# A change to a kernel

A Trainium2 kernel in Tile for eight cores. Each change is traced through the code before it is run; then its result is given, and at the end why.

## The reference

~~~python
import numpy as np
import jax
import jax.numpy as jnp
def _softmax(x, axis=-1):
    return jax.nn.softmax(x, axis=axis)
def _gelu(x):
    return jax.nn.gelu(x, approximate=True)
def _silu(x):
    return jax.nn.silu(x)
def _sigmoid(x):
    return jax.nn.sigmoid(x)
def _layernorm(x, axis=-1, eps=1e-05):
    m = jnp.mean(x, axis=axis, keepdims=True)
    v = jnp.var(x, axis=axis, keepdims=True)
    return (x - m) / jnp.sqrt(v + eps)
def _scatter_add(tgt, idx, src, axis=0):
    return tgt.at[idx].add(src)
def _segment_sum(src, seg, n):
    return jax.ops.segment_sum(src, seg, n)
kernel_name = 'mk_rec_standalone_d1_rec_r8_8570af'
def setup_float32(seed: int=0):
    np.random.seed(seed)
    _w = jnp.asarray
    def _rec_inputs():
        import jax
        import jax.numpy as jnp
        _rk = jax.random.key(0)
        r_x = -0.000611745 + 1.00059 * jax.random.normal(jax.random.fold_in(_rk, 1), (512, 39, 32), jnp.float32)
        return r_x
    r_x = _rec_inputs()
    def _L0_rec_setup():
        import jax, jax.numpy as jnp
        import numpy as np
        LAYER_SIZE = [200, 200, 200]
        SPLIT_HALF = True
        key = jax.random.key(0)
        ks = jax.random.split(key, 8)
        B, F0, D = (256, 39, 32)
        field_nums = [F0]
        for i, s in enumerate(LAYER_SIZE):
            field_nums.append(s // 2 if SPLIT_HALF and i != len(LAYER_SIZE) - 1 else s)
        inp = {'x': jax.random.normal(ks[0], (B, F0, D), dtype=jnp.float32)}
        for i, s in enumerate(LAYER_SIZE):
            fan_in = field_nums[i] * F0
            scale = float(np.sqrt(6.0 / (fan_in + s)))
            inp[f'W{i}'] = jax.random.uniform(ks[1 + i], (fan_in, s), dtype=jnp.float32, minval=-scale, maxval=scale)
            inp[f'b{i}'] = jnp.zeros((s,), dtype=jnp.float32)
        return inp
    _L0_rec_all = _L0_rec_setup()
    _L0_rec_in = {k: v for k, v in _L0_rec_all.items() if k in ('W0', 'W1', 'W2', 'b0', 'b1', 'b2')}
    del _L0_rec_all
    return {'r_x': r_x, 'L0_rec_W0': _L0_rec_in['W0'], 'L0_rec_W1': _L0_rec_in['W1'], 'L0_rec_W2': _L0_rec_in['W2'], 'L0_rec_b0': _L0_rec_in['b0'], 'L0_rec_b1': _L0_rec_in['b1'], 'L0_rec_b2': _L0_rec_in['b2']}
def reference_float32(r_x, L0_rec_W0, L0_rec_W1, L0_rec_W2, L0_rec_b0, L0_rec_b1, L0_rec_b2):
    import jax
    import jax.numpy as jnp
    def _L0_rec_ref(x, W0, W1, W2, b0, b1, b2):
        import jax, jax.numpy as jnp
        import numpy as np
        LAYER_SIZE = [200, 200, 200]
        SPLIT_HALF = True
        Ws = [W0, W1, W2]
        bs = [b0, b1, b2]
        B, F0, D = x.shape
        hidden = x
        finals = []
        n_layers = len(LAYER_SIZE)
        for i in range(n_layers):
            z = jnp.einsum('bmd,bnd->bmnd', x, hidden).reshape(B, -1, D)
            cur = jnp.einsum('bcd,co->bod', z, Ws[i]) + bs[i][None, :, None]
            cur = jax.nn.relu(cur)
            if SPLIT_HALF and i != n_layers - 1:
                half = LAYER_SIZE[i] // 2
                hidden, direct = (cur[:, :half, :], cur[:, half:, :])
            else:
                direct = cur
                hidden = cur
            finals.append(direct)
        result = jnp.concatenate(finals, axis=1)
        return jnp.sum(result, axis=-1)
    y = _L0_rec_ref(r_x, L0_rec_W0, L0_rec_W1, L0_rec_W2, L0_rec_b0, L0_rec_b1, L0_rec_b2)
    return y
_drawn_inputs = setup_float32
def setup_float32(seed=0):
    import zlib
    import numpy as np
    out = dict(_drawn_inputs(seed))
    spreads = {'L0_rec_b0': (0.0, 0.1), 'L0_rec_b1': (0.0, 0.1), 'L0_rec_b2': (0.0, 0.1)}
    factors = {}
    for name, (base, spread) in spreads.items():
        noise = np.random.default_rng([zlib.crc32(name.encode()), seed]).standard_normal(out[name].shape)
        drawn = base * np.exp(spread * noise) if base else spread * noise
        out[name] = jnp.asarray(drawn.astype(out[name].dtype))
    for name, factor in factors.items():
        out[name] = (out[name] * factor).astype(out[name].dtype)
    return out
def setup_inputs():
    return {k: jnp.asarray(v).astype(jnp.bfloat16) for k, v in setup_float32(0).items()}
def reference(**inputs):
    out = reference_float32(**{k: v.astype(jnp.float32) for k, v in inputs.items()})
    return jax.tree.map(lambda v: v.astype(jnp.bfloat16), out)
~~~

## The kernel

This version passes the check below.

~~~python
from contextlib import ExitStack
import concourse.bass as bass
from concourse import mybir
from concourse.masks import make_identity
BF = mybir.dt.bfloat16
F32 = mybir.dt.float32
MUL = mybir.AluOpType.mult
RELU = mybir.ActivationFunctionType.Relu
NB = 64
T = 512
NG = 4
F = 39
SUB = T // 128
def input_shard_spec():
    return {"r_x": (("core_a", "core_b", "hbm"), None, None)}
def kernel(tc, ins, outs):
    nc = tc.nc
    x, out = ins["r_x"], outs[0]
    W = [ins["L0_rec_W0"], ins["L0_rec_W1"], ins["L0_rec_W2"]]
    B = [ins["L0_rec_b0"], ins["L0_rec_b1"], ins["L0_rec_b2"]]
    xd = nc.dram_tensor("xd", [40, NB * 32], BF)
    hd = [[nc.dram_tensor(f"hd{l}_{g}", [100, T], BF) for g in range(NG)] for l in range(2)]
    with ExitStack() as es:
        con = es.enter_context(tc.tile_pool(name="con", bufs=1))
        zp = es.enter_context(tc.tile_pool(name="zp", bufs=6))
        wk = es.enter_context(tc.tile_pool(name="wk", bufs=4))
        pa = es.enter_context(tc.tile_pool(name="pa", bufs=4, space=bass.MemoryType.PSUM))
        pt = es.enter_context(tc.tile_pool(name="pt", bufs=2, space=bass.MemoryType.PSUM))
        po = es.enter_context(tc.tile_pool(name="po", bufs=1, space=bass.MemoryType.PSUM))
        ident = con.tile([128, 128], BF, name="ident")
        ones4 = con.tile([128, 124], BF, name="ones4")
        XB = con.tile([128, NB * 32], BF, name="XB")
        XA = con.tile([128, 13, NB * 32], BF, name="XA")
        X = con.tile([128, 8, NB * 32], BF, name="X")
        W0 = con.tile([128, 13, 200], BF, name="W0")
        WL = [con.tile([128, 8, 4, 200], BF, name=f"WL{l}") for l in range(2)]
        H = [con.tile([128, 4, T], BF, name=f"H{i}") for i in range(3)]
        osum = po.tile([64, 400], F32, name="osum")
        make_identity(nc, ident[:])
        nc.gpsimd.memset(ones4[:], 0.0)
        for c in range(4):
            nc.gpsimd.memset(ones4[32 * c:32 * c + 32, 60 + c:61 + c], 1.0)
        nc.gpsimd.memset(XB[96:128, :], 1.0)
        nc.gpsimd.memset(XA[96:128, 0, :], 1.0)
        nc.gpsimd.memset(X[96:128, 7, :], 1.0)
        for i in range(3):
            nc.gpsimd.memset(H[i][96:128, :, :], 1.0)
        for l in range(2):
            nc.gpsimd.memset(WL[l][96:128, 7, :, :], 0.0)
        nc.sync.dma_start(xd[0:F, :].rearrange("m (b d) -> m b d", d=32), x.rearrange("b m d -> m b d"))
        def load_XA(t0, t1):
            for mm in range(3):
                nc.sync.dma_start(XB[F * mm:F * mm + F, t0:t1], xd[0:F, t0:t1])
            for mm in range(3):
                nc.sync.dma_start(
                    XA[F * mm:F * mm + F, :, t0:t1],
                    xd[mm:F:3, t0:t1].rearrange("c (o t) -> o c t", o=1).to_broadcast([F, 13, t1 - t0]))
        def load_X(t0, t1):
            for r in range(5):
                nj = 8 if r < 4 else 7
                nc.sync.dma_start(
                    X[25 * r:25 * r + 25, 0:nj, t0:t1],
                    xd[r:F:5, t0:t1].rearrange("c (o t) -> o c t", o=1).to_broadcast([25, nj, t1 - t0]))
        def load_W(l, j0, j1):
            w = W[l + 1]
            for j in range(j0, j1):
                nr = 5 if j < 7 else 4
                nc.scalar.dma_start(
                    WL[l][0:25 * nr, j, :, :],
                    w[500 * j:500 * j + 100 * nr, :].rearrange("(p i) o -> p i o", i=4))
            if j1 == 8:
                nc.scalar.dma_start(WL[l][125:126, 7, 3, :], B[l + 1].rearrange("(a o) -> a o", a=1))
        nc.scalar.dma_start(W0[0:117, :, :], W[0].rearrange("(k p) o -> p k o", p=117))
        nc.scalar.dma_start(W0[117:118, 0, :], B[0].rearrange("(a o) -> a o", a=1))
        load_XA(0, T)
        load_XA(T, 2 * T)
        load_X(0, T)
        load_W(0, 0, 8)
        load_XA(2 * T, 4 * T)
        load_X(T, 4 * T)
        load_W(1, 0, 8)
        first = [True]
        def accs():
            return [pa.tile([128, 2, 200], F32, name="acc", tag="acc") for _ in range(SUB // 2)]
        def mm4(acc, ztile, K, wap, k, nk):
            for s in range(SUB):
                nc.tensor.matmul(
                    acc[s // 2][:, s % 2, :], ztile[0:K, s * 128:(s + 1) * 128], wap,
                    start=(k == 0 and s % 2 == 0), stop=(k == nk - 1), skip_group_check=True)
        def finish(l, g, acc, last):
            rr = []
            for a in range(SUB // 2):
                r = wk.tile([128, 2, 200], BF, name="r", tag="r")
                nc.scalar.activation(r[:], acc[a][:], RELU)
                rr.append(r)
            if l < 2:
                tp = pt.tile([128, T], BF, name="tp", tag="tp")
                for s in range(SUB):
                    nc.tensor.transpose(tp[0:100, s * 128:(s + 1) * 128], rr[s // 2][:, s % 2, 0:100], ident[:])
                ht = wk.tile([128, T], BF, name="ht", tag="ht")
                nc.scalar.activation(ht[0:100, :], tp[0:100, :], mybir.ActivationFunctionType.Copy)
                nc.sync.dma_start(hd[l][g][:, :], ht[0:100, :])
            lo, w = (100, 100) if l < 2 else (0, 200)
            for s in range(SUB):
                gs = g * SUB + s
                nc.tensor.matmul(
                    osum[:, 100 * l:100 * l + w], ones4[:, 60 - 4 * gs:124 - 4 * gs],
                    rr[s // 2][:, s % 2, lo:200], start=first[0], stop=(last and s == SUB - 1),
                    skip_group_check=True)
                first[0] = False
            if l < 2:
                Hb = H[hcnt[0] % 3]
                hcnt[0] += 1
                for r in range(5):
                    nc.sync.dma_start(Hb[25 * r:25 * r + 25, :, :], hd[l][g].rearrange("(q i) t -> q i t", i=4))
                hcur[(l, g)] = Hb
        hcnt = [0]
        hcur = {}
        def layer0(g):
            acc = accs()
            t0 = g * T
            for c in range(13):
                z = zp.tile([128, T], BF, name="z0", tag="z0")
                K = 118 if c == 0 else 117
                nc.vector.tensor_tensor(z[0:K, :], XA[0:K, c, t0:t0 + T], XB[0:K, t0:t0 + T], MUL)
                mm4(acc, z, K, W0[0:K, c, :], c, 13)
            finish(0, g, acc, False)
        def layer(l, g):
            acc = accs()
            t0 = g * T
            Hb = hcur[(l - 1, g)]
            for j in range(8):
                P = 125 if j < 7 else 126
                z = zp.tile([128, 4, T], BF, name="z", tag="z")
                nc.vector.tensor_tensor(
                    z[0:P], X[0:P, j:j + 1, t0:t0 + T].to_broadcast([P, 4, T]), Hb[0:P], MUL)
                for i in range(4):
                    K = 125 if j < 7 else (100 if i < 3 else 126)
                    mm4(acc, z[:, i, :], K, WL[l - 1][0:K, j, i, :], 4 * j + i, 32)
            finish(l, g, acc, l == 2 and g == NG - 1)
        order = [(0, 0), (0, 1), (1, 0), (0, 2), (1, 1), (2, 0), (0, 3), (1, 2), (2, 1), (1, 3), (2, 2), (2, 3)]
        for l, g in order:
            if l == 0:
                layer0(g)
            else:
                layer(l, g)
        mine = con.tile([64, 400], BF, name="mine")
        every = con.tile([64, 8, 400], BF, name="every")
        nc.vector.tensor_copy(mine[:], osum[:])
        with tc.collective(replica_groups=[list(range(8))], shared_outs=[every[:]], sems=1) as cc:
            (recv,) = cc.sems
            inc = cc.remote_dma_broadcast_einops(every[:], mine[:], remote_sem=recv, repeat="R p f -> S p R f")
            cc.wait_inc(recv, inc, acquire=[every[:]])
        nc.sync.dma_start(out.rearrange("(r p) f -> p r f", r=8), every[:])
~~~

## The check

Each version is built for the chip and then run in the instruction-level simulator with its race detector on. The run must end, and the outputs must be finite and agree with the reference within bounds. A version can fail by a data race, a semaphore race, a deadlock, NaN or inf, wrong values, a read of memory that it has not written, or a refusal by the build. The simulator fills memory that was never written with NaN and refuses most reads of bytes that still belong to an earlier tile. Tile gives a tile its slot at its first write; tiles of one tag take their slots in the order in which the code first writes them, while other ready work may be reordered; a deadlock over slots is found when the kernel is built.

## Change 1, to the kernel above

~~~diff
--- before.py
+++ after.py
@@ -1,83 +1,134 @@
 from contextlib import ExitStack
+import ml_dtypes
+import numpy as np
 import concourse.bass as bass
 from concourse import mybir
 from concourse.masks import make_identity
 BF = mybir.dt.bfloat16
 F32 = mybir.dt.float32
 MUL = mybir.AluOpType.mult
+ADD = mybir.AluOpType.add
 RELU = mybir.ActivationFunctionType.Relu
+COPY = mybir.ActivationFunctionType.Copy
 NB = 64
 T = 512
 NG = 4
 F = 39
 SUB = T // 128
+NSEL = 2
 def input_shard_spec():
     return {"r_x": (("core_a", "core_b", "hbm"), None, None)}
+def l0_tables():
+    sel = np.zeros((F, 7, 117), np.float32)
+    msk = np.zeros((117, 20), np.float32)
+    for p in range(117):
+        mm, n = divmod(p, F)
+        pi = n // 3
+        for t in range(7):
+            ina = t <= pi <= t + 6
+            c = t if ina else (7 + t if t < 6 else 7 + pi)
+            sel[3 * c + mm, t, p] = 1.0
+            v = 0.5 if c == pi else 1.0
+            if ina:
+                msk[p, t] = v
+            elif t < 6:
+                msk[p, 7 + t] = v
+            else:
+                msk[p, 13 + pi] = v
+    return sel.reshape(F, 7 * 117).astype(ml_dtypes.bfloat16), msk
 def kernel(tc, ins, outs):
     nc = tc.nc
     x, out = ins["r_x"], outs[0]
     W = [ins["L0_rec_W0"], ins["L0_rec_W1"], ins["L0_rec_W2"]]
     B = [ins["L0_rec_b0"], ins["L0_rec_b1"], ins["L0_rec_b2"]]
-    xd = nc.dram_tensor("xd", [40, NB * 32], BF)
+    NT_ = NB * 32
+    xd = nc.dram_tensor("xd", [40, NT_], BF)
     hd = [[nc.dram_tensor(f"hd{l}_{g}", [100, T], BF) for g in range(NG)] for l in range(2)]
+    sel_np, msk_np = l0_tables()
+    selc = nc.inline_tensor(sel_np, "selc")
+    mskc = nc.inline_tensor(msk_np, "mskc")
     with ExitStack() as es:
         con = es.enter_context(tc.tile_pool(name="con", bufs=1))
         zp = es.enter_context(tc.tile_pool(name="zp", bufs=6))
+        z0p = es.enter_context(tc.tile_pool(name="z0p", bufs=8))
         wk = es.enter_context(tc.tile_pool(name="wk", bufs=4))
         pa = es.enter_context(tc.tile_pool(name="pa", bufs=4, space=bass.MemoryType.PSUM))
-        pt = es.enter_context(tc.tile_pool(name="pt", bufs=2, space=bass.MemoryType.PSUM))
+        pt = es.enter_context(tc.tile_pool(name="pt", bufs=3, space=bass.MemoryType.PSUM))
         po = es.enter_context(tc.tile_pool(name="po", bufs=1, space=bass.MemoryType.PSUM))
         ident = con.tile([128, 128], BF, name="ident")
         ones4 = con.tile([128, 124], BF, name="ones4")
-        XB = con.tile([128, NB * 32], BF, name="XB")
-        XA = con.tile([128, 13, NB * 32], BF, name="XA")
-        X = con.tile([128, 8, NB * 32], BF, name="X")
-        W0 = con.tile([128, 13, 200], BF, name="W0")
+        sel = con.tile([F, 7 * 117], BF, name="sel")
+        msk = con.tile([117, 20], F32, name="msk")
+        XA = con.tile([128, NT_], BF, name="XA")
+        XA0 = con.tile([128, NSEL * T], BF, name="XA0")
+        XB = con.tile([128, 7, NT_ - NSEL * T], BF, name="XB")
+        X = con.tile([128, 8, NT_], BF, name="X")
+        WN = con.tile([117, 13, 200], BF, name="WN")
+        WT = con.tile([117, 13, 200], BF, name="WT")
+        WE = con.tile([117, 6, 200], BF, name="WE")
+        W0 = con.tile([128, 7, 200], BF, name="W0")
         WL = [con.tile([128, 8, 4, 200], BF, name=f"WL{l}") for l in range(2)]
-        H = [con.tile([128, 4, T], BF, name=f"H{i}") for i in range(3)]
+        H = [con.tile([128, 4, T], BF, name=f"H{i}") for i in range(5)]
         osum = po.tile([64, 400], F32, name="osum")
+        tg = NSEL * T
+        nbg = tg // 32
+        for mm in range(3):
+            nc.sync.dma_start(XA0[F * mm:F * mm + F, :].rearrange("m (b d) -> m b d", d=32),
+                              x[0:nbg].rearrange("b m d -> m b d"))
+        nc.scalar.dma_start(sel[:], selc[:, :])
+        nc.scalar.dma_start(msk[:], mskc[:, :])
+        w0 = W[0].rearrange("(c p) o -> p c o", p=117)
+        w0t = W[0].rearrange("(n c m) o -> m n c o", n=F, m=3)
+        for c0, c1 in ((0, 3), (7, 10), (3, 7), (10, 13)):
+            nc.sync.dma_start(WN[:, c0:c1, :], w0[:, c0:c1, :])
+            for mm in range(3):
+                (nc.scalar if mm < 2 else nc.sync).dma_start(WT[F * mm:F * mm + F, c0:c1, :], w0t[mm, :, c0:c1, :])
+        nc.scalar.dma_start(W0[117:118, 0, :], B[0].rearrange("(a o) -> a o", a=1))
         make_identity(nc, ident[:])
         nc.gpsimd.memset(ones4[:], 0.0)
         for c in range(4):
             nc.gpsimd.memset(ones4[32 * c:32 * c + 32, 60 + c:61 + c], 1.0)
-        nc.gpsimd.memset(XB[96:128, :], 1.0)
-        nc.gpsimd.memset(XA[96:128, 0, :], 1.0)
-        nc.gpsimd.memset(X[96:128, 7, :], 1.0)
-        for i in range(3):
+        for i in range(5):
             nc.gpsimd.memset(H[i][96:128, :, :], 1.0)
         for l in range(2):
             nc.gpsimd.memset(WL[l][96:128, 7, :, :], 0.0)
+        nc.gpsimd.memset(XA[96:128, tg:], 1.0)
+        nc.gpsimd.memset(XB[96:128, 0, :], 1.0)
+        nc.gpsimd.memset(X[96:128, 7, :], 1.0)
         nc.sync.dma_start(xd[0:F, :].rearrange("m (b d) -> m b d", d=32), x.rearrange("b m d -> m b d"))
-        def load_XA(t0, t1):
-            for mm in range(3):
-                nc.sync.dma_start(XB[F * mm:F * mm + F, t0:t1], xd[0:F, t0:t1])
-            for mm in range(3):
-                nc.sync.dma_start(
-                    XA[F * mm:F * mm + F, :, t0:t1],
-                    xd[mm:F:3, t0:t1].rearrange("c (o t) -> o c t", o=1).to_broadcast([F, 13, t1 - t0]))
+        def bc(ap, n, reps):
+            return ap.rearrange("c (o t) -> o c t", o=1).to_broadcast([n, ap.shape[0], ap.shape[1]])
         def load_X(t0, t1):
             for r in range(5):
                 nj = 8 if r < 4 else 7
-                nc.sync.dma_start(
-                    X[25 * r:25 * r + 25, 0:nj, t0:t1],
-                    xd[r:F:5, t0:t1].rearrange("c (o t) -> o c t", o=1).to_broadcast([25, nj, t1 - t0]))
+                nc.sync.dma_start(X[25 * r:25 * r + 25, 0:nj, t0:t1], bc(xd[r:F:5, t0:t1], 25, nj))
         def load_W(l, j0, j1):
             w = W[l + 1]
             for j in range(j0, j1):
                 nr = 5 if j < 7 else 4
-                nc.scalar.dma_start(
+                nc.sync.dma_start(
                     WL[l][0:25 * nr, j, :, :],
                     w[500 * j:500 * j + 100 * nr, :].rearrange("(p i) o -> p i o", i=4))
             if j1 == 8:
-                nc.scalar.dma_start(WL[l][125:126, 7, 3, :], B[l + 1].rearrange("(a o) -> a o", a=1))
-        nc.scalar.dma_start(W0[0:117, :, :], W[0].rearrange("(k p) o -> p k o", p=117))
-        nc.scalar.dma_start(W0[117:118, 0, :], B[0].rearrange("(a o) -> a o", a=1))
-        load_XA(0, T)
-        load_XA(T, 2 * T)
+                nc.sync.dma_start(WL[l][125:126, 7, 3, :], B[l + 1].rearrange("(a o) -> a o", a=1))
+        def load_XB():
+            t0 = tg
+            for mm in range(3):
+                nc.sync.dma_start(XA[F * mm:F * mm + F, t0:], xd[0:F, t0:])
+                nc.sync.dma_start(XB[F * mm:F * mm + F, 0:6, :], bc(xd[21 + mm:F:3, t0:], F, 6))
+            for mm in range(3):
+                for t in range(7):
+                    nc.sync.dma_start(
+                        XB[F * mm + 3 * t:F * mm + 3 * t + 21, t, :],
+                        xd[3 * t + mm:3 * t + mm + 1, t0:].to_broadcast([21, NT_ - t0]))
+                nc.sync.dma_start(
+                    XB[F * mm:F * mm + 18, 6, :],
+                    xd[21 + mm:F:3, t0:].rearrange("c (o t) -> c o t", o=1).to_broadcast([6, 3, NT_ - t0]))
         load_X(0, T)
         load_W(0, 0, 8)
-        load_XA(2 * T, 4 * T)
-        load_X(T, 4 * T)
+        load_XB()
+        load_X(T, 2 * T)
+        load_X(2 * T, 4 * T)
         load_W(1, 0, 8)
         first = [True]
         def accs():
@@ -87,6 +138,8 @@
                 nc.tensor.matmul(
                     acc[s // 2][:, s % 2, :], ztile[0:K, s * 128:(s + 1) * 128], wap,
                     start=(k == 0 and s % 2 == 0), stop=(k == nk - 1), skip_group_check=True)
+        hcnt = [0]
+        hcur = {}
         def finish(l, g, acc, last):
             rr = []
             for a in range(SUB // 2):
@@ -98,7 +151,7 @@
                 for s in range(SUB):
                     nc.tensor.transpose(tp[0:100, s * 128:(s + 1) * 128], rr[s // 2][:, s % 2, 0:100], ident[:])
                 ht = wk.tile([128, T], BF, name="ht", tag="ht")
-                nc.scalar.activation(ht[0:100, :], tp[0:100, :], mybir.ActivationFunctionType.Copy)
+                nc.scalar.activation(ht[0:100, :], tp[0:100, :], COPY)
                 nc.sync.dma_start(hd[l][g][:, :], ht[0:100, :])
             lo, w = (100, 100) if l < 2 else (0, 200)
             for s in range(SUB):
@@ -109,21 +162,43 @@
                     skip_group_check=True)
                 first[0] = False
             if l < 2:
-                Hb = H[hcnt[0] % 3]
+                Hb = H[hcnt[0] % 5]
                 hcnt[0] += 1
                 for r in range(5):
                     nc.sync.dma_start(Hb[25 * r:25 * r + 25, :, :], hd[l][g].rearrange("(q i) t -> q i t", i=4))
                 hcur[(l, g)] = Hb
-        hcnt = [0]
-        hcur = {}
-        def layer0(g):
+        def z_sel(g):
+            zs = []
+            for t in range(7):
+                ps = pt.tile([128, T], F32, name="ps", tag="tp")
+                nc.tensor.matmul(ps[0:117, :], sel[:, 117 * t:117 * t + 117], XA0[0:F, g * T:(g + 1) * T],
+                                 start=True, stop=True)
+                z = z0p.tile([128, T], BF, name="z0", tag="z0")
+                if t == 0:
+                    nc.vector.memset(z[96:128, :], 1.0)
+                nc.vector.tensor_tensor(z[0:117, :], XA0[0:117, g * T:(g + 1) * T], ps[0:117, :], MUL)
+                zs.append(z)
+            return zs
+        def fold():
+            for c0, c1 in ((0, 3), (7, 10), (3, 7), (10, 13)):
+                nc.vector.tensor_tensor(WN[:, c0:c1, :], WN[:, c0:c1, :], WT[:, c0:c1, :], ADD)
+            for t in range(7):
+                nc.scalar.activation(WE[:, t, :] if t < 6 else W0[0:117, 6, :], WN[:, t, :], COPY, scale=msk[:, t:t + 1])
+            for t in range(6):
+                nc.vector.scalar_tensor_tensor(W0[0:117, t, :], WN[:, 7 + t, :], msk[:, 7 + t:8 + t], WE[:, t, :], MUL, ADD)
+            for t in range(6):
+                nc.vector.scalar_tensor_tensor(W0[0:117, 6, :], WN[:, 7 + t, :], msk[:, 13 + t:14 + t], W0[0:117, 6, :], MUL, ADD)
+        def layer0(g, zs=None):
             acc = accs()
-            t0 = g * T
-            for c in range(13):
-                z = zp.tile([128, T], BF, name="z0", tag="z0")
+            t0 = (g - NSEL) * T
+            for c in range(7):
                 K = 118 if c == 0 else 117
-                nc.vector.tensor_tensor(z[0:K, :], XA[0:K, c, t0:t0 + T], XB[0:K, t0:t0 + T], MUL)
-                mm4(acc, z, K, W0[0:K, c, :], c, 13)
+                if zs is not None:
+                    z = zs[c]
+                else:
+                    z = z0p.tile([128, T], BF, name="z0", tag="z0")
+                    nc.vector.tensor_tensor(z[0:K, :], XB[0:K, c, t0:t0 + T], XA[0:K, g * T:(g + 1) * T], MUL)
+                mm4(acc, z, K, W0[0:K, c, :], c, 7)
             finish(0, g, acc, False)
         def layer(l, g):
             acc = accs()
@@ -138,7 +213,11 @@
                     K = 125 if j < 7 else (100 if i < 3 else 126)
                     mm4(acc, z[:, i, :], K, WL[l - 1][0:K, j, i, :], 4 * j + i, 32)
             finish(l, g, acc, l == 2 and g == NG - 1)
-        order = [(0, 0), (0, 1), (1, 0), (0, 2), (1, 1), (2, 0), (0, 3), (1, 2), (2, 1), (1, 3), (2, 2), (2, 3)]
+        zs = z_sel(0)
+        fold()
+        layer0(0, zs)
+        layer0(1, z_sel(1))
+        order = [(0, 2), (0, 3), (1, 0), (1, 1), (2, 0), (1, 2), (2, 1), (1, 3), (2, 2), (2, 3)]
         for l, g in order:
             if l == 0:
                 layer0(g)
~~~

### Trace

1. The diff in order.
 - `l0_tables`, `selc`, `mskc`: constant tables [39, 819] and [117, 20].
 - Pools: new `z0p` (8 bufs). `pt` goes from 2 to 3 bufs, its tag "tp" shared by `tp` and `ps`.
 - Tiles: new `sel`, `msk`, `XA0`, `WN`, `WT`, `WE`. `XA` and `XB` swap roles, `W0` shrinks to 7 chunks, `H` grows to five.
 - Loads: `XA0`, tables, `WN`, `WT` and the bias. `load_XA` is replaced by `load_XB`, and `load_W` moves to the sync queue.
 - `z_sel`, `fold`, a 7-chunk `layer0`, a new order and `hcnt[0] % 5`.

2. Tables. With p = 39*mm + n and pi = n//3, chunk t picks block c. For t=0, pi 0..6 take c=0 and pi 7..12 take c=7. For t=3, pi 3..9 take c=3 and the rest take c=10. For t=6, pi 6..12 take c=6 and pi 0..5 take c=7+pi, so at most 12. Is every unordered block pair covered once? For c=0..6 the differences pi-c are 0..6. For c=7..12 they are 0..12-c, then -c..-8 from t<6 and -7 from t=6, which modulo 13 completes 0..6. Each pair of different blocks appears once, and the diagonal carries 0.5. The mask columns reach 13+5=18, inside 20. This closes.

3. Fold. `WN[p,c]` is row (3c+mm)*39+n. `w0t`, from `"(n c m) o -> m n c o"`, gives row n*39+3c+mm, its transpose. The column ranges 0-3, 7-10, 3-7, 10-13 cover all thirteen. `W0[0:117, t, :]` becomes WN[7+t]*msk[7+t] + WE[t]. Chunk 6 starts as WN[6]*msk[6] and gains WN[7+t]*msk[13+t] for t=0..5, matching step 2. `scale=msk[:, t:t+1]` is a per-partition scale, which the Trainium skill's ScalarE page allows for ACTIVATE. Row 117 of chunk 0 comes from the bias DMA, and no fold write reaches it.

4. `z_sel`. The matmul contracts 39 rows of `sel` with `XA0[0:F, ...]` and fills 512 fp32 columns of `ps`, exactly one bank. Row p of the result is x[3c+mm], and `XA0` row p is x[n]. The tensor_tensor has one PSUM and one SBUF input, which VectorE may take. Is row 117 written for K=118? `nc.vector.memset(z[96:128, :], 1.0)` precedes the product over rows 0..116, so row 117 holds 1.

5. Slots. `z_sel(0)` holds seven of eight z0 slots. `layer0(0, zs)` reads them all before `z_sel(1)` is traced. The ninth first write waits on a matmul already issued, and that matmul depends on `fold`, which needs no z0 slot. PSUM banks are 4 + 3 + 1 = 8. The "tp" tiles each end at a VectorE or ScalarE read that needs no later "tp" tile. No cycle is found.

6. Space in bytes per partition. Constants: 256+248+1638+80+4096+2048+14336+32768+5200+5200+2400+2800+25600+20480+800+6400 = 124350. Pools: zp 24576, z0p 8192, wk 3200+4096. The sum is 164414, well under about 208 KiB.

7. `load_XB`, first part, mm=0. `bc(xd[21 + mm:F:3, t0:], F, 6)` takes rows 21,24,...,36, six rows. Rearranged they have shape [1, 6, 1024], broadcast to [39, 6, 1024]: only the size-1 dim grows. The destination `XB[0:39, 0:6, :]` agrees. For mm=2 the rows are 23..38, also six.

8. Second part. For t=0, mm=0, `xd[0:1, t0:].to_broadcast([21, NT_ - t0])` is [1,1024] to [21,1024], landing on rows 0..20. For t=6 it lands on rows 18..38. Both agree with the tables, since pi t..t+6 is n 3t..3t+20.

9. Third part: `xd[21 + mm:F:3, t0:].rearrange("c (o t) -> c o t", o=1).to_broadcast([6, 3, NT_ - t0])`. The slice is [6, 1024]. The pattern puts c first, so the operand is [6, 1, 1024]. The target is [6, 3, 1024]. Dim 0 stays 6. Dim 1 goes from 1 to 3.
 Does the intent match it? Rows n=0..17 need x[21+mm+3*(n//3)], each row three times. That calls for [6, 1, 1024] widened in the middle, i.e. `c o t`. Every other `to_broadcast` in the file widens a size-1 dim only, as in `X[0:P, j:j + 1, ...]`. This expression is the likely place of a refusal, on the first trip, mm=0, while the kernel is traced.

10. Could it be accepted? If dim 1 held the features and dim 0 the repeats, row n would receive x[21+mm+3*(n%3)]. At n=3 that is x[21] rather than x[24], and layer 0 of groups 2 and 3 would be wrong. Nothing printed shows the builder checking this shape, so wrong values remain a lesser possibility.

11. Remaining places. `XA[96:128, tg:]` and `XB[96:128, 0, :]` are set to 1 before the loads, so row 117 yields the bias. `layer0(2)` reads XB columns 0..511 and XA columns 1024..1535, both loaded. H with five buffers: the sixth use returns to H[0] after its reader (1,0), and the tracked dependency orders the write. In `load_X`, r=4 gives seven rows for nj=7, as needed.

12. Weighing. Tables, fold, slots and space all close. The likely fault is step 9: the broadcast to [6, 3, 1024] in `load_XB`. It is met on every schedule, before any instruction runs. The forecast is a refusal while the kernel is built, with wrong values the alternative should such a broadcast be let through.

Verdict before the run: the build refuses it (chance of passing: 6 in 100).

### Result

The version passed the check.

## Why change 1 passed

A near version gave wrong values:

~~~text
AssertionError: relative error 2.639929e-01 > 2e-2
assert 0.2639928765741523 < 0.02
~~~

From that version to this one:

~~~diff
--- before.py
+++ after.py
@@ -69,5 +69,5 @@
         W0 = con.tile([128, 7, 200], BF, name="W0")
         WL = [con.tile([128, 8, 4, 200], BF, name=f"WL{l}") for l in range(2)]
-        H = [con.tile([128, 4, T], BF, name=f"H{i}") for i in range(3)]
+        H = [con.tile([128, 4, T], BF, name=f"H{i}") for i in range(5)]
         osum = po.tile([64, 400], F32, name="osum")
         tg = NSEL * T
@@ -89,5 +89,5 @@
         for c in range(4):
             nc.gpsimd.memset(ones4[32 * c:32 * c + 32, 60 + c:61 + c], 1.0)
-        for i in range(3):
+        for i in range(5):
             nc.gpsimd.memset(H[i][96:128, :, :], 1.0)
         for l in range(2):
@@ -163,5 +163,5 @@
                 first[0] = False
             if l < 2:
-                Hb = H[hcnt[0] % 3]
+                Hb = H[hcnt[0] % 5]
                 hcnt[0] += 1
                 for r in range(5):
~~~

The place that could most easily have broken is the rotation of the H buffers. The new code runs all four layer-0 groups, two by direct calls and two from `order`, before `layer(1, 0)`, so four results are live together. `Hb = H[hcnt[0] % 5]` gives (0,0) to (0,3) H[0] to H[3], and (1,0) H[4]. The sixth use, (1,1), returns to H[0], whose reader (1,0) stands earlier in the code. (1,2) then takes H[1] after (1,1) read it, and (1,3) takes H[2] after (1,2) read it.

The near version has `H[hcnt[0] % 3]`. There (0,3) is the fourth use and overwrites H[0] before `layer(1, 0)` reads `hcur[(0, 0)]`, so group 0 multiplies its x by group 3's layer-0 output. That is finite and wrong: `relative error 2.639929e-01 > 2e-2`. Tile orders conflicting accesses to one tile as the code writes them, so neither a race nor a stale-read report follows.

Three buffers sufficed in the first kernel because its `order` interleaved the layers, with (1,0) before (0,2) and (2,0) before (0,3), so that each reuse came after the buffer's last reader. The deciding rule, that a buffer must outlive its last reader in program order, comes from the code; the message fits it.

The two versions share `load_XB`, and this one passed, so its broadcast was built and its values agreed.

On a chip. No chip run of this version is shown, and a pass in the simulator leaves that open.

The trace in hindsight. Step 9 went wrong. It took the call `.to_broadcast([6, 3, NT_ - t0])` for the likely place of a refusal, although its pattern `c o t` gives a [6, 1, 1024] operand, of which only the size-1 dim is widened, as in the other calls. The pass shows that the call is not refused. Step 12 took that refusal over as the likely fault, so its forecast falls with it.

Step 10's reading, x[21+mm+3*(n%3)], would feed 15 of the 18 rows per `mm` a wrong feature in groups 2 and 3; the agreement within 2e-2 makes that unlikely too. The printed pattern `c o t`, widened in the middle, gives row n x[21+mm+3*(n//3)]. The needed order, n//3, follows from `c = t if ina else (7 + t if t < 6 else 7 + pi)`.

Step 11 did reach the rotation and judged the sixth use rightly, but in passing: it did not follow the seventh and eighth uses, nor ask what the old count of three would do under the new order. The sums of step 6 hold on a recount.

To carry over. When a change reorders layers over hand-rotated buffers, list which group holds each buffer and its last reader in code order before accepting the modulus. A shape call is no proof of a refusal when its printed pattern widens a size-1 dim only.
